# A change to a kernel

A Trainium2 kernel in raw Bass. Each change is traced through the code before it is run; then its result is given, and at the end why.

## The inputs

From the reference program:

~~~python
kernel_name = 'mk_prb_d1_jaxref_r8_335738'
_drawn_inputs = setup_inputs
def setup_inputs(seed: int=0):
    np.random.seed(seed)
    _w = jnp.asarray
    def _L0_attn_setup():
        import jax, jax.numpy as jnp
        import numpy as np
        B, T = (4, 256)
        D_MODEL = 128
        N_HEADS = 8
        HEAD_DIM = 32
        KV_LRANK = 64
        def _orthogonalize_per_head(w):
            chunks = w.reshape(N_HEADS, HEAD_DIM, D_MODEL)
            def ns(m):
                A = m @ m.T
                Bm = 1.5 * jnp.eye(HEAD_DIM, dtype=m.dtype) - 0.5 * A
                return Bm @ m
            return jax.vmap(ns)(chunks).reshape(w.shape)
        key = jax.random.key(seed)
        ks = jax.random.split(key, 6)
        def lin(k, out_dim, in_dim):
            bound = 1.0 / np.sqrt(in_dim)
            return jax.random.uniform(k, (out_dim, in_dim), jnp.float32, -bound, bound)
        Wq = _orthogonalize_per_head(lin(ks[0], N_HEADS * HEAD_DIM, D_MODEL))
        return {'x': jax.random.normal(ks[1], (B, T, D_MODEL), jnp.float32), 'Wq': Wq, 'Wkv_down': lin(ks[2], KV_LRANK, D_MODEL), 'Wk_up': lin(ks[3], N_HEADS * HEAD_DIM, KV_LRANK), 'Wv_up': lin(ks[4], N_HEADS * HEAD_DIM, KV_LRANK), 'Wo': lin(ks[5], D_MODEL, N_HEADS * HEAD_DIM)}
    _L0_attn_in = _L0_attn_setup()
    def _L0_ffn_setup():
        import jax, jax.numpy as jnp
        import numpy as np
        B, T, D, F, E = (4, 256, 128, 512, 8)
        key = jax.random.key(seed)
        k = jax.random.split(key, 7)
        x = jax.random.normal(k[0], (B, T, D), dtype=jnp.float32)
        wr = jax.random.normal(k[1], (D,), dtype=jnp.float32)
        br = jnp.zeros((), dtype=jnp.float32)
        W1 = jax.random.normal(k[2], (E, D, F), dtype=jnp.float32) * 0.02
        b1 = jnp.zeros((E, F), dtype=jnp.float32)
        W2 = jax.random.normal(k[3], (E, F, D), dtype=jnp.float32) * 0.02
        b2 = jnp.zeros((E, D), dtype=jnp.float32)
        return {'x': x, 'wr': wr, 'br': br, 'W1': W1, 'b1': b1, 'W2': W2, 'b2': b2}
    _L0_ffn_in = _L0_ffn_setup()
    _d = {'L0_attn_x': _L0_attn_in['x'], 'L0_attn_Wq': _L0_attn_in['Wq'], 'L0_attn_Wkv_down': _L0_attn_in['Wkv_down'], 'L0_attn_Wk_up': _L0_attn_in['Wk_up'], 'L0_attn_Wv_up': _L0_attn_in['Wv_up'], 'L0_attn_Wo': _L0_attn_in['Wo'], 'L0_ffn_wr': _L0_ffn_in['wr'], 'L0_ffn_br': _L0_ffn_in['br'], 'L0_ffn_W1': _L0_ffn_in['W1'], 'L0_ffn_b1': _L0_ffn_in['b1'], 'L0_ffn_W2': _L0_ffn_in['W2'], 'L0_ffn_b2': _L0_ffn_in['b2']}
    _x0 = _d['L0_attn_x']
    _d['L0_attn_x'] = jax.random.normal(jax.random.fold_in(jax.random.key(seed), 1), (32, 256, 128), dtype=_x0.dtype)
    del _x0
    return _d
def setup_inputs(seed=0):
    import zlib
    import numpy as np
    out = dict(_drawn_inputs(seed))
    spreads = {'L0_ffn_b1': (0.0, 0.8), 'L0_ffn_b2': (0.0, 0.8)}
    factors = {'L0_attn_Wq': 7.008,
     'L0_attn_Wkv_down': 4.32,
     'L0_attn_Wk_up': 6.992,
     'L0_attn_Wv_up': 4.04,
     'L0_attn_Wo': 4.083,
     'L0_ffn_wr': 6.754,
     'L0_ffn_W1': 8.0,
     'L0_ffn_W2': 8.0}
    for name, (base, spread) in spreads.items():
        noise = np.random.default_rng([zlib.crc32(name.encode()), seed]).standard_normal(out[name].shape)
        drawn = base * np.exp(spread * noise) if base else spread * noise
        out[name] = jnp.asarray(drawn.astype(out[name].dtype))
    for name, factor in factors.items():
        out[name] = (out[name] * factor).astype(out[name].dtype)
    return out
~~~

## The kernel

This version passes the check below. Parts that the changes do not touch are left out, as marked.

~~~python
from contextlib import ExitStack
import concourse.bass as bass
from concourse import mybir
P = 128
F32 = mybir.dt.float32
F16 = mybir.dt.float16
I32 = mybir.dt.int32
ALU = mybir.AluOpType
ACT = mybir.ActivationFunctionType
AX = mybir.AxisListType
WS = 16.0
EPS = 1e-5
def attention_moe_block(nc, x, wqT, wkvd, wkupT, wvupT, woT, wr, br, W1, b1T, W2, b2, out):
    B, T, D = x.shape
    HD = 32
    NH = wqT.shape[1] // HD
    R = wkvd.shape[0]
    E, _, F = W1.shape
    NTOK = B * T
    NC = NTOK // P
    SB = 4 * P
    NSB = NTOK // SB
    HG = 4
    NG = NH // HG
    NU = NSB * NG
    UPI = 4
    NIT = NU // UPI
    LEAD = 13
    WSTEP = (8, 10)
    EARLY = len(WSTEP)
    LATE_AT = {2: 7, 3: 9, 4: 10, 5: 11, 6: 12, 7: 13}
    LATE = {u: e for e, u in LATE_AT.items()}
    FC = F // P
    NT = NC + E
    NTC = NT - 1
    NB = 7
    W1E = 2 * F + 8
    WE = W1E + 2 * F
    SCALE = float(HD) ** -0.5
# ... lines 40 to 43 left out
    xsort = nc.dram_tensor("xsort", ((NT + 1) * P, D), F32).ap()
    ysort = nc.dram_tensor("ysort", (NT * P, D), F32).ap()
    wsplit = nc.dram_tensor("wsplit", (E, P, WE // 2), F32).ap()
    with ExitStack() as ctx:
        def sb(name, shape, dt):
            return ctx.enter_context(nc.sbuf_tensor(name, shape, dt))
        def sem(name):
            return ctx.enter_context(nc.semaphore(name))
        acc = sb("acc", [P, NC, D], F32)
        xn_all = sb("xn_all", [P, NC, D], F32)
        wf32 = xn_all[:, :, :].rearrange("p c d -> p (c d)")
        wf = wf32.bitcast(F16)
# ... lines 56 to 71 left out
        ident = sb("ident", [P, P], F32)
        ident16 = sb("ident16", [P, P], F16)
        ones = sb("ones", [P, P], F32)
        wr_s = sb("wr_s", [D, 4], F16)
# ... lines 76 to 78 left out
        b2s = sb("b2s", [P, D], F16)
        pos = sb("pos", [P, NC], I32)
        texp = sb("texp", [P, 88], I32)
        zpos = sb("zpos", [P, E], I32)
# ... lines 83 to 93 left out
        b2_f = prob_f[:, 2432:2432 + D]
        stats = padd_f[:, 0:NC * 6].rearrange("p (c s) -> p c s", s=6)
        lnb = padd_f[:, 384:384 + NC * 6].rearrange("p (s c) -> p s c", c=NC)
        ones16 = padd_f[0:16, 768:768 + SB // 2].bitcast(F16)
        keys, kf, kgt, ef = (padd_f[:, 1024 + 64 * i:1088 + 64 * i] for i in range(4))
# ... lines 99 to 104 left out
        earlier = oT_f[:, 1280:1344].bitcast(F16)
# ... lines 106 to 130 left out
        psum = ctx.enter_context(nc.psum_tensor("psum", [P, 8, 512], F32))
        bank = [psum[:, i, :] for i in range(8)]
# ... lines 133 to 158 left out
        dve_keys = sem("dve_keys")
# ... lines 160 to 165 left out
        pe_key = sem("pe_key")
# ... lines 167 to 173 left out
        act_kh = sem("act_kh")
        dve_ql = sem("dve_ql")
        dve_kl = sem("dve_kl")
        act_v = sem("act_v")
# ... lines 178 to 211 left out
        sp_out = sem("sp_out")
        def experts_of(first, count, engine):
            return nc.values_load_multi_w_load_instructions(
                texp[0:1, first + 2:first + 2 + count], engines=[engine], min_val=0, max_val=E - 1,
                skip_runtime_bounds_check_because="a count of 0 to 8 experts, limited to 7 on the chip")[1]
        block = ctx.enter_context(nc.Block())
        def unit_of(it, k):
            return it * UPI + k
        def four_banks(u, n):
            return isinstance(u, int) and 8 * u + n >= 8 * NU - 12
        def st_bank(u, n):
            return n % 4 if four_banks(u, n) else 2 + n % 2
        @block.sync
        def _(sp):
            def rows_of(dram, chunk, n):
                return dram[chunk * P:(chunk + n) * P, :].rearrange("(b p i) d -> p b i d", p=P, i=2)
            def acc_of(chunk, n):
                return acc[:, chunk:chunk + n, :].rearrange("p (b i) d -> p b i d", i=2)
            for s in range(4):
                sp.dma_start(acc_of(4 * s, 4), rows_of(x_rows, 4 * s, 4)).then_inc(sp_x0[s], 16)
            def load_x(q):
                sp.dma_start(acc_of(q * NC // 4, NC // 4), rows_of(x_rows, q * NC // 4, NC // 4)).then_inc(sp_x[q], 16)
            load_x(1)
            for dst, src in ((wq_f, wqT), (wkvd_f, wkvd), (wkup_f, wkupT), (wvup_f, wvupT),
                             (wo_s[:].rearrange("p g d -> p (g d)"), woT), (b1c[:], b1T),
                             (b2_f[0:E], b2), (b2_f[32:32 + E], b2),
                             (wr_f, wr.rearrange("(p o) -> p o", o=1)), (br_f, br.partition_broadcast(P))):
                sp.dma_start(dst, src).then_inc(sp_small, 16)
            load_x(2)
            load_x(3)
            def load_weights(e):
                sp.dma_start(wstage[e][:, 0:F], W1[e]).then_inc(sp_w[e], 16)
                sp.dma_start(wstage[e][:, F:2 * F].rearrange("p (c d) -> p c d", c=FC),
                             W2[e].rearrange("(c p) d -> p c d", p=P)).then_inc(sp_w[e], 16)
            def store_zeros():
                sp.dma_start(xsort[NC * P:NT * P, :].rearrange("(p n) d -> p (n d)", p=P), zero).then_inc(sp_zero, 16)
            def load_late(e):
                i = e % 2
                if e >= EARLY + 2:
                    sp.wait_ge(dve_lw, e - EARLY - 1)
                sp.dma_start(lraw[i][:, 0:F], W1[e]).then_inc(sp_lw[i], 16)
                sp.dma_start(lraw[i][:, F:2 * F].rearrange("p (c d) -> p c d", c=FC),
                             W2[e].rearrange("(c p) d -> p c d", p=P)).then_inc(sp_lw[i], 16)
            def store_late(e):
                i = e % 2
                sp.wait_ge(dve_lw, e - EARLY + 1)
                sp.dma_start(wsplit[e, :, 0:F], lout[i][:, 0:F]).then_inc(sp_ls[i], 16)
                sp.dma_start(wsplit[e, :, W1E // 2:], lout[i][:, F:2 * F]).then_inc(sp_ls[i], 16)
            def store_weights(e):
                sp.wait_ge(dve_wl, e + 1)
                sp.dma_start(wsplit[e, :, 0:F], wout_f[e][:, 0:F]).then_inc(sp_ws[e], 16)
                sp.dma_start(wsplit[e, :, W1E // 2:], wout_f[e][:, F:2 * F]).then_inc(sp_ws[e], 16)
            def load_max(w, k):
                sp.wait_ge(act_mT, w + 1)
                sp.dma_start(stk[96:97, k % 4, 1, :, :], mT[0:16, :]).then_inc(sp_mrow, 16)
            def load_stack(v, k):
                def part(row, side, src):
                    sp.dma_start(stk[row:row + 32, k % 4, side, :, :], split[:, k % 2, src, :]
                                 ).then_inc(sp_stk[k % 4], 16)
                sp.wait_ge(act_qh, v + 1)
                part(64, 1, 1)
                part(0, 1, 1)
                sp.wait_ge(dve_ql, v + 1)
                part(32, 1, 3)
                sp.wait_ge(act_kh, v + 1)
# ... lines 277 to 280 left out
            def store_out(s, chunk, row):
                sp.wait_ge(dve_out, s + 1)
                sp.dma_start(out_rows[bass.ds(row, SB), :].rearrange("(b p i) d -> p b i d", p=P, i=2),
                             acc[:, bass.ds(chunk, 4), :].rearrange("p (b i) d -> p b i d", i=2)).then_inc(sp_out, 16)
            def load_w2(e):
                g = 4 + e // 2
                sp.wait_ge(pool_scat[g % 2], 128 * (g // 2 + 1))
                if e >= EARLY:
                    sp.wait_ge(sp_ls[e % 2], 32 * ((e - EARLY) // 2 + 1))
                sp.dma_start(wf32[:, e * F:(e + 1) * F], wsplit[e, :, W1E // 2:]).then_inc(sp_wf, 16)
# ... lines 291 to 309 left out
            def body(it, half, first, last):
                for k in range(UPI):
# ... lines 312 to 314 left out
                    if stores:
                        chunk, row = (s * 4, s * SB) if isinstance(s, int) else (sp.snap(s * 4), sp.snap(s * SB))
                    if half == 0 and u == NU // 2 - 1:
                        for par in range(2):
# ... lines 319 to 329 left out
            def load_group(g):
                sp.dma_start(xs[:, 4 * (g % 2):4 * (g % 2) + 4, :],
                             xsort[4 * P * g:4 * P * (g + 1), :].rearrange("(c p) d -> p c d", p=P)
                             ).then_inc(sp_ld[g % 2], 16)
            def store_group(g):
                sp.wait_ge(dve_y, min(4 * g + 4, NTC))
                sp.dma_start(ysort[4 * P * g:4 * P * (g + 1), :].rearrange("(c p) d -> p c d", p=P),
                             ys[:, 4 * (g % 2):4 * (g % 2) + 4, :]).then_inc(sp_st[g % 2], 16)
            def load_w1(t, e):
                if t >= NB:
                    sp.wait_ge(act_h32, t - NB + 1)
                sp.dma_start(w1_f[:, t % NB, :], wsplit[bass.ds(e, 1), :, 0:W1E // 2].squeeze(0)).then_inc(sp_w1[t % NB], 16)
            def first_weights():
                sp.wait_ge(dve_rt, 3)
                ex.extend(experts_of(0, 8, mybir.EngineType.SP))
                for i in range(2):
                    sp.wait_ge(sp_ls[i], 32 * ((E - EARLY) // 2))
                for t in range(NB):
                    load_w1(t, ex[t])
# ... lines 349 to 381 left out
            sp.wait_ge(sp_b1, 16)
            body(0, 0, True, False)
            for it in range(1, NIT // 2):
                body(it, 0, False, False)
            experts()
            body(NIT // 2, 1, True, False)
            with sp.Fori(NIT // 2 + 1, NIT - 1) as it:
                body(it, 1, False, False)
            body(NIT - 1, 1, False, True)
            store_out(NSB - 2, NC - 8, NTOK - 2 * SB)
            for bb in range(2):
                sp.wait_ge(dve_out, NSB + bb)
                first = NC - 4 + 2 * bb
                sp.dma_start(rows_of(out_rows, first, 2), acc_of(first, 2)).then_inc(sp_out, 16)
            sp.wait_ge(sp_out, 16 * (NSB + 1))
        @block.gpsimd
        def _(pool):
            c = [0]
            def step(ins):
                c[0] += 1
                ins.then_inc(pool_const, 1)
                pool.wait_ge(pool_const, c[0])
            step(nc.gpsimd.memset(ident[:], 0.0))
            step(nc.gpsimd.affine_select(out=ident[:], in_=ident[:], compare_op=ALU.not_equal, fill=1.0,
                                         base=0, pattern=[[-1, P]], channel_multiplier=1))
            step(nc.gpsimd.tensor_copy(ident16[:], ident[:]))
            step(nc.gpsimd.memset(ones[:], 1.0))
            step(nc.gpsimd.memset(ones16, 1.0))
# ... lines 410 to 419 left out
            def norm(s):
                pool.wait_ge(dve_ln, s // 4 + 1)
                for ch in (4 * s + 2, 4 * s + 3):
                    ins = nc.gpsimd.tensor_scalar(xn_all[:, ch, :], acc[:, ch, :], lnb[:, 3, ch:ch + 1],
                                                  lnb[:, 4, ch:ch + 1], ALU.mult, ALU.add)
                ins.then_inc(pool_xn, 1)
            def variance(q):
                ch = slice(q * NC // 4, (q + 1) * NC // 4)
                pool.wait_ge(dve_stat, (q + 1) * NC // 4)
                me, m2e, mo, m2o = (stats[:, ch, i] for i in (1, 2, 4, 5))
                TT, TS = nc.gpsimd.tensor_tensor, nc.gpsimd.tensor_scalar
# ... lines 431 to 438 left out
            def router_weights():
                pool.wait_ge(sp_small, 16 * 10)
                step(nc.gpsimd.tensor_copy(wr_i, wr_f))
                step(nc.gpsimd.tensor_copy(wr_c, wr_i))
                step(nc.gpsimd.tensor_scalar(wr_s[:, 0:1], wr_c, WS, None, ALU.mult))
                step(nc.gpsimd.tensor_tensor(wr_d, wr_f, wr_c, ALU.subtract))
                step(nc.gpsimd.tensor_scalar(wr_d, wr_d, WS, None, ALU.mult))
                step(nc.gpsimd.tensor_copy(wr_s[:, 1:2], wr_d))
                step(nc.gpsimd.tensor_tensor(wr_s[:, 2:3], wr_d, wr_s[:, 1:2], ALU.subtract))
# ... lines 448 to 455 left out
            def expert_rows():
                step(nc.gpsimd.memset(sel[:], 0.0))
                for base in (0, -32):
                    step(nc.gpsimd.affine_select(out=sel[:], in_=sel[:], compare_op=ALU.not_equal, fill=WS,
                                                 base=base, pattern=[[-1, E], [0, P]], channel_multiplier=1))
            def scatter_zeros(e):
                nc.gpsimd.indirect_dma_start(
                    out=xsort, out_offset=bass.IndirectOffsetOnAxis(ap=zpos[:, e:e + 1], axis=0),
                    in_=ztile, in_offset=None).then_inc(pool_zero, 16)
            def hidden_low(t, k):
                pool.wait_ge(dve_hh, t + 1)
                nc.gpsimd.tensor_tensor(hl[:, k, :], h32[:, k % 2, :], hh[:, k, :], ALU.subtract).then_inc(pool_hl, 1)
            def hidden_lows():
                with pool.Fori(0, NTC // 4) as it:
                    for k in range(4):
                        hidden_low(it * 4 + k, k)
                for t in range(NTC // 4 * 4, NTC):
                    hidden_low(t, t % 4)
            def scatter(i):
                g, j = i // 8, (i + NC // 2) % NC
                if i % 8 == 0 and g >= 2:
                    pool.wait_ge(pool_scat[g % 2], 128 * (g // 2))
                nc.gpsimd.indirect_dma_start(
                    out=xsort, out_offset=bass.IndirectOffsetOnAxis(ap=pos[:, j:j + 1], axis=0),
                    in_=xn_all[:, j, :], in_offset=None).then_inc(pool_scat[g % 2], 16)
            def gather(s, i):
                if s >= 2 and i == 0:
                    pool.wait_ge(dve_out, s - 1)
                j = 4 * s + i
                nc.gpsimd.indirect_dma_start(
                    out=yg[:, s % 2, i, :], out_offset=None, in_=ysort,
                    in_offset=bass.IndirectOffsetOnAxis(ap=pos[:, j:j + 1], axis=0)
                ).then_inc(pool_g[s % 2], 16)
            for u in range(NU):
# ... lines 490 to 497 left out
                for n in range(8):
# ... lines 499 to 514 left out
                    if n in (0, 1, 3, 5, 7) and 2 <= u < NU // 2:
                        j = 5 * (u - 2) + done
                        done += 1
                        if j < NC:
                            scatter(j)
                    if n % 2 == 1 and u >= NU // 2:
                        gather(u - NU // 2, n // 2)
        @block.scalar
        def _(act):
            n = [0]
            def cast(dst, src, scale):
                n[0] += 1
                nc.scalar.activation(dst, src, ACT.Copy, scale=scale).then_inc(act_cast, 1)
            def norm(s):
                for ch in (4 * s, 4 * s + 1):
                    ins = nc.scalar.activation(xn_all[:, ch, :], acc[:, ch, :], ACT.Identity,
                                               scale=lnb[:, 3, ch:ch + 1], bias=lnb[:, 4, ch:ch + 1])
                ins.then_inc(act_xn, 1)
            def evac(s):
                act.wait_ge(pe_xT, s + 1)
                nc.scalar.activation(xTh[:, s * SB:(s + 1) * SB], bank[2 + s % 3], ACT.Copy).then_inc(act_xTh, 1)
            def expert_weights(e):
                act.wait_ge(sp_w[e], 32)
                nc.scalar.activation(wblk[e][:, :, 0, :], wstage[e].rearrange("p (b n) -> p b n", b=8),
                                     ACT.Copy, scale=WS).then_inc(act_w, 1)
            def q_high(v, k, b=6):
                act.wait_ge(pe_q, v + 1)
                if not isinstance(v, int) or v >= 2:
                    j = (k + 2) % 4
                    act.wait_ge(sp_stk[j], (v - 2 - j) * 24 + 96)
                nc.scalar.activation(split[:, k % 2, 1, :], bank[b], ACT.Copy,
                                     scale=1.0 / WS).then_inc(act_qh, 1)
            def k_high(v, k, b=7):
                act.wait_ge(pe_k, v + 1)
                if not isinstance(v, int) or v >= 2:
                    j = (k + 2) % 4
                    act.wait_ge(sp_stk[j], (v - 2 - j) * 24 + 96)
                nc.scalar.activation(split[:, k % 2, 2, :], bank[b], ACT.Copy,
                                     scale=1.0 / WS).then_inc(act_kh, 1)
            def root(q):
                cols = slice(q * NC // 4, (q + 1) * NC // 4)
                if q < 2:
                    act.wait_ge(dve_var, q + 1)
                else:
                    act.wait_ge(pool_var, q - 1)
                nc.scalar.activation(lnb[:, 2, cols], lnb[:, 1, cols], ACT.Sqrt).then_inc(act_sd, 1)
            def v_copy(v, k):
                act.wait_ge(pe_v, v + 1)
                if not isinstance(v, int) or v >= 4:
                    act.wait_ge(pe_pv, v * 2 - 4 - 2 * (k % 2))
                nc.scalar.activation(vt[:, (k // 2) % 2, 2 * (k % 2):2 * (k % 2) + 2, :].rearrange("p a c -> p (a c)"),
                                     bank[6], ACT.Copy, scale=1.0 / WS).then_inc(act_v, 1)
            def exp(u, n, first):
                act.wait_ge(pe_st, 8 * u + n + 1)
                bb, h = n // 4, n % 4
                if h == 0 and not first:
                    act.wait_ge(pe_pv, 2 * (u - 1) + bb + 1)
                nc.scalar.activation(prob[:, bb, h, :, :].rearrange("p a c -> p (a c)"), bank[st_bank(u, n)],
                                     ACT.Exp, scale=SCALE).then_inc(act_exp, 1)
            def recip(b, par):
                act.wait_ge(pe_pv, b + 1)
                if not isinstance(b, int) or b > 0:
                    act.wait_ge(act_rinv, b)
                nc.scalar.activation(lnl[:], bank[4 + par][:, T:2 * T], ACT.Ln).then_inc(act_ln, 1)
                act.wait_ge(act_ln, b + 1)
                if not isinstance(b, int) or b >= 2:
                    act.wait_ge(dve_on, b - 1)
                nc.scalar.activation(rinv[:, par, :], lnl[:], ACT.Exp, scale=-1.0).then_inc(act_rinv, 1)
            def max_T(w, b=4):
                act.wait_ge(pe_mT, w + 1)
                if not isinstance(w, int) or w > 0:
                    act.wait_ge(sp_mrow, 16 * w)
                nc.scalar.activation(mT[0:16, :], bank[b][:, 0:64].bitcast(F16)[0:16, :],
                                     ACT.Copy).then_inc(act_mT, 1)
            def late_weights(e):
                i = e % 2
                act.wait_ge(sp_lw[i], 32 * ((e - EARLY) // 2 + 1))
                if e >= EARLY + 2:
                    act.wait_ge(sp_ls[i], 32 * ((e - EARLY) // 2))
                else:
                    act.wait_ge(pool_scat[i], 128 * 2)
                nc.scalar.activation(lblk[i][:, :, 0, :], lraw[i].rearrange("p (b n) -> p b n", b=8),
                                     ACT.Copy, scale=WS).then_inc(act_lw, 1)
            def body(it, first, last):
                for k in range(UPI):
                    u = unit_of(it, k)
                    f = first and k == 0
                    late = LATE.get(u) if isinstance(u, int) else None
                    qk = not (last and k >= 1)
                    nxt = not (last and k == 3)
# ... lines 605 to 626 left out
            def hidden_out(t):
                act.wait_ge(pe_h, t + 1)
                if t >= 2:
                    act.wait_ge(pool_hl, t - 1)
                b1 = w1_f[:, t % NB, F:F + FC]
                for fc in range(FC):
                    f = slice(fc * P, (fc + 1) * P)
                    ins = nc.scalar.activation(h32[:, t % 2, f], bank[4 + (t + 2) % 4][:, f], ACT.Relu,
                                               bias=b1[:, fc:fc + 1])
                ins.then_inc(act_h32, 1)
# ... lines 637 to 676 left out
            for e in range(EARLY):
                act.wait_ge(sp_ws[e], 32)
            body(0, True, False)
            for it in range(1, NIT // 2):
                body(it, False, False)
            for bb in range(2):
                recip(NU - 2 + bb, bb)
            for t in range(NTC):
                hidden_out(t)
            body(NIT // 2, True, False)
            with act.Fori(NIT // 2 + 1, NIT - 1) as it:
                body(it, False, False)
            body(NIT - 1, False, True)
            for bb in range(2):
                recip(2 * NU - 2 + bb, bb)
        @block.vector
        def _(dve):
            V = nc.vector
# ... lines 695 to 701 left out
            def step(ins):
                c[0] += 1
                ins.then_inc(dve_keys, 1)
                dve.wait_ge(dve_keys, c[0])
            def statistics(s):
                if s < 4:
                    dve.wait_ge(sp_x0[s], 16)
                else:
                    dve.wait_ge(sp_x[s // 4], 16)
                for ch in range(4 * s, 4 * s + 4):
                    V.bn_stats(stats[:, ch:ch + 1, :], acc[:, ch:ch + 1, :]).then_inc(dve_stat, 1)
            def variance(q):
                ch = slice(q * NC // 4, (q + 1) * NC // 4)
                dve.wait_ge(dve_stat, (q + 1) * NC // 4)
                me, m2e, mo, m2o = (stats[:, ch, i] for i in (1, 2, 4, 5))
                V.tensor_tensor(lnb[:, 5, ch], me, mo, ALU.add).then_inc(dve_stat2, 1)
# ... lines 718 to 725 left out
            def scale_bias(q):
                ch = slice(q * NC // 4, (q + 1) * NC // 4)
                dve.wait_ge(act_sd, q + 1)
                step(V.reciprocal(lnb[:, 3, ch], lnb[:, 2, ch]))
                if q < 2:
                    dve.wait_ge(dve_var, q + 1)
                else:
                    dve.wait_ge(pool_var, q - 1)
                V.scalar_tensor_tensor(lnb[:, 4, ch], lnb[:, 0, ch], -1.0, lnb[:, 3, ch],
                                       ALU.mult, ALU.mult).then_inc(dve_ln, 1)
                dve.wait_ge(dve_ln, q + 1)
            def low_T(s):
                dve.wait_ge(act_xTh, s + 1)
                cols = slice(s * SB, (s + 1) * SB)
                V.tensor_tensor(xTl[:, cols], bank[2 + s % 3], xTh[:, cols], ALU.subtract).then_inc(dve_xTl, 1)
            def low_part(v, k, done, high, idx_h, idx_l, b):
                dve.wait_ge(high, v + 1)
                V.scalar_tensor_tensor(split[:, k % 2, idx_l, :], bank[b], 1.0 / WS,
                                       split[:, k % 2, idx_h, :], ALU.mult, ALU.subtract
                                       ).then_inc(done, 1)
            def q_low(v, k, b=6):
                low_part(v, k, dve_ql, act_qh, 1, 3, b)
            def k_low(v, k, b=7):
                low_part(v, k, dve_kl, act_kh, 2, 0, b)
            def low(dst, src, high, scale):
                V.scalar_tensor_tensor(dst, src, scale, high, ALU.mult, ALU.subtract).then_inc(dve_ws, 1)
            def weight_lows():
                dve.wait_ge(act_cast, 4)
                low(wq_s[:, 1, :], wq_f, wq_s[:, 0, :], WS)
                low(b2s[32:32 + E, :], b2_f[32:32 + E, :], b2s[32:32 + E, :], WS)
                dve.wait_ge(act_cast, 6)
                low(wk_s[:, 1, :], bank[6][:, 0:256], wk_s[:, 0, :], WS)
                low(wv_s[:, 1, :], bank[6][:, 256:512], wv_s[:, 0, :], WS)
            def expert_ids(part):
                if part == 0:
                    dve.wait_ge(pe_key, NSB)
                    step(V.reduce_sum(keys, bank[5][:, 0:6 * NC].rearrange("p (c s) -> p c s", s=6), AX.X))
                    step(V.tensor_scalar(keys, keys, 1.0 / WS, br_f, ALU.mult, ALU.add))
                    step(V.tensor_copy(ki, keys))
# ... lines 765 to 768 left out
                if part == 2:
                    step(V.tensor_copy(ki, kf))
                    step(V.tensor_scalar(ki, ki, E - 1, None, ALU.bitwise_and))
                    step(V.tensor_copy(ef, ki))
                    V.tensor_tensor(oh, ef.unsqueeze(1).broadcast_to([P, E, NC]),
                                    iota_e.unsqueeze(2).broadcast_to([P, E, NC]), ALU.is_equal).then_inc(dve_oh, 1)
            def weights_low(e):
                dve.wait_ge(act_w, e + 1)
                V.scalar_tensor_tensor(wblk[e][:, :, 1, :], wstage[e].rearrange("p (b n) -> p b n", b=8), WS,
                                       wblk[e][:, :, 0, :], ALU.mult, ALU.subtract).then_inc(dve_wl, 1)
            def ranks(part):
# ... lines 780 to 783 left out
                if part == 1:
                    dve.wait_ge(dve_rank, 1)
                    step(V.tensor_copy(upto[:, 1:E + 1], cum[:, :, NC - 1]))
                    step(V.tensor_tensor(n_e, upto[:, 1:E + 1], upto[:, 0:E], ALU.subtract))
                if part == 2:
# ... lines 789 to 801 left out
                if part == 5:
                    dve.wait_ge(dve_rank, 2)
                    step(V.tensor_tensor(cum, cum, off_e.unsqueeze(2).broadcast_to([P, E, NC]), ALU.add))
                if part == 6:
                    step(V.tensor_tensor(cum, cum, oh, ALU.mult))
# ... lines 807 to 809 left out
            def tile_experts(part):
                if part == 0:
                    dve.wait_ge(pe_v, 6)
                    step(V.tensor_tensor(cmp, ct_e.unsqueeze(1).broadcast_to([P, 88, E]),
                                         iota_t.unsqueeze(2).broadcast_to([P, 88, E]), ALU.is_le))
                else:
                    step(V.reduce_sum(tsum, cmp, AX.X))
                    step(V.tensor_scalar(tsum, tsum, float(E - 1), None, ALU.min))
                    V.tensor_copy(texp[:], tsum).then_inc(dve_rt, 1)
            def row_max(w, n, k):
                dve.wait_ge(pe_s, 8 * w + n + 1)
                bb, h = n // 4, n % 4
                col = 4 * h + 2 * bb
                if n == 0 and (not isinstance(w, int) or w >= 2):
                    dve.wait_ge(pe_mT, w - 1)
                V.tensor_reduce(negm[:, k % 2, col:col + 2], bank[n % 2].rearrange("p (a c) -> p a c", a=2),
                                AX.X, ALU.max, negate=True).then_inc(dve_max, 1)
            def normalise(b, par, k, s):
                dve.wait_ge(act_rinv, b + 1)
                if par == 0 and k % 2 == 0 and (not isinstance(s, int) or s >= 2):
                    dve.wait_ge(pe_wo, s - 1)
                V.tensor_tensor(oT[:, (k // 2) % 2, k % 2, par * T:(par + 1) * T], bank[4 + par][:, 0:T],
                                rinv[:, par, :], ALU.mult).then_inc(dve_on, 1)
            def last_experts():
                dve.wait_ge(pool_g[1], (NSB - 2) * 32 + 64)
                a4 = acc[:, NC - 4:NC, :]
                V.scalar_tensor_tensor(a4, yg[:, 1, :, :], 1.0 / (WS * WS), a4, ALU.mult, ALU.add
                                       ).then_inc(dve_part, 1)
            def last_half(bb):
                dve.wait_ge(dve_part, 1)
                dve.wait_ge(pe_wo, NSB + bb)
                a2 = acc[:, NC - 4 + 2 * bb:NC - 2 + 2 * bb, :]
                V.tensor_tensor(a2, bank[7 - bb][:, 0:256].rearrange("p (c d) -> p c d", c=2), a2,
                                ALU.add).then_inc(dve_out, 1)
            def residual(s):
                dve.wait_ge(pe_wo, s + 1)
                a4 = acc[:, bass.ds(s * 4, 4), :]
                V.tensor_tensor(a4, bank[7].rearrange("p (c d) -> p c d", c=4), a4,
                                ALU.add).then_inc(dve_acc, 1)
            def key_add(u, n, heads=1):
                bb, h = n // 4, n % 4
                dve.wait_ge(act_exp, 8 * u + n + 1)
                if n % 4 == 0 or n == 7:
                    if not isinstance(u, int) or u > 0:
                        dve.wait_ge(pe_pv, 2 * (u - 1) + bb + 1)
                hs = slice(h + 1 - heads, h + 1)
                V.tensor_tensor(padd[:, bb, hs], prob[:, bb, hs, 0, :], prob[:, bb, hs, 1, :],
                                ALU.add).then_inc(dve_add, 1)
            def expert_sum(s, par):
                dve.wait_ge(dve_acc, s + 1)
                dve.wait_ge(pool_g[par], (s - par) * 32 + 64)
                a4 = acc[:, bass.ds(s * 4, 4), :]
                V.scalar_tensor_tensor(a4, yg[:, par, :, :], 1.0 / (WS * WS), a4, ALU.mult, ALU.add
                                       ).then_inc(dve_out, 1)
            def late_low(e):
                i = e % 2
                dve.wait_ge(act_lw, e - EARLY + 1)
                V.scalar_tensor_tensor(lblk[i][:, :, 1, :], lraw[i].rearrange("p (b n) -> p b n", b=8), WS,
                                       lblk[i][:, :, 0, :], ALU.mult, ALU.subtract).then_inc(dve_lw, 1)
# ... lines 869 to 908 left out
            def tok_high(t):
                dve.wait_ge(pe_fT, t + 1)
                if t >= 4:
                    dve.wait_ge(pe_h, t - 3)
                V.tensor_copy(fTh[:, t % 4, :], bank[t % 2][:, 0:P]).then_inc(dve_fTh, 1)
            def tok_low(t):
                dve.wait_ge(dve_fTh, t + 1)
                V.tensor_tensor(fTl[:, t % 4, :], bank[t % 2][:, 0:P], fTh[:, t % 4, :], ALU.subtract
                                ).then_inc(dve_fTl, 1)
            def hid_high(t):
                dve.wait_ge(act_h32, t + 1)
                if t >= 4:
                    dve.wait_ge(pe_y, t - 3)
                V.tensor_copy(hh[:, t % 4, :], h32[:, t % 2, :]).then_inc(dve_hh, 1)
            def y_out(t):
                dve.wait_ge(pe_y, t + 1)
                if t % 4 == 0 and t >= 8:
                    dve.wait_ge(sp_st[t // 4 % 2], t // 8 * 16)
                V.reduce_sum(ys[:, t % 8, :], bank[2 + t % 2][:, 0:2 * D].rearrange("p (a d) -> p d a", a=2), AX.X
                             ).then_inc(dve_y, 1)
            def finish_unit(u):
                for bb in range(2):
                    normalise(2 * u + bb, bb, 3, u // 2)
# ... lines 932 to 970 left out
            for n in range(2, LEAD - 8):
                row_max(1, n, 1)
                expert_ids(n - 2)
            body(0, 0, True, False)
            for it in range(1, NIT // 2):
                body(it, 0, False, False)
            key_add(NU // 2 - 1, 7, 2)
            for t in range(2):
                tok_high(t)
                tok_low(t)
            finish_unit(NU // 2 - 1)
            for t in range(NTC):
                if t + 2 < NTC:
                    tok_high(t + 2)
                hid_high(t)
                if t + 2 < NTC:
                    tok_low(t + 2)
                if t >= 2:
                    y_out(t - 2)
            for i in range(2):
                row_max(NU // 2 + 1, LEAD - 8 + i, NU // 2 + 1)
                y_out(NTC - 2 + i)
            body(NIT // 2, 1, True, False)
            with dve.Fori(NIT // 2 + 1, NIT - 1) as it:
                body(it, 1, False, False)
            body(NIT - 1, 1, False, True)
            expert_sum(NSB - 2, 0)
            normalise(2 * NU - 2, 0, 3, NSB - 1)
            last_experts()
            normalise(2 * NU - 1, 1, 3, NSB - 1)
            for bb in range(2):
                last_half(bb)
        @block.tensor
        def _(pe):
            mm = nc.tensor.matmul
            pe.wait_ge(pool_const, 4)
            def split_mm(dst, lh, ll, rh, rl):
                mm(dst, lh, rh, start=True, stop=False)
                mm(dst, lh, rl, start=False, stop=False)
                return mm(dst, ll, rh, start=False, stop=True)
            def proj_q(v, sbv, k, b=6):
                cols, toks = slice(k % 2 * P, (k % 2 + 1) * P), bass.ds(sbv * SB, SB)
                split_mm(bank[b], wq_s[:, 0, cols], wq_s[:, 1, cols], xTh[:, toks], xTl[:, toks]
                         ).then_inc(pe_q, 1)
            def proj_k(v, sbv, k, b=7):
                cols, toks = slice(k % 2 * P, (k % 2 + 1) * P), bass.ds(sbv * SB, SB)
                split_mm(bank[b], wk_s[:, 0, cols], wk_s[:, 1, cols], xTh[:, toks], xTl[:, toks]
                         ).then_inc(pe_k, 1)
            def token_T(s):
                pe.wait_ge(act_xn, s + 1)
                pe.wait_ge(pool_xn, s + 1)
                if s >= 3:
                    pe.wait_ge(dve_xTl, s - 2)
                for i in range(4):
                    ins = nc.tensor.transpose(bank[2 + s % 3][:, i * P:(i + 1) * P], xn_all[:, s * 4 + i, :], ident[:])
                ins.then_inc(pe_xT, 1)
            def token_keys(s):
                pe.wait_ge(dve_xTl, s + 1)
                for c in range(4 * s, 4 * s + 4):
                    toks = slice(c * P, (c + 1) * P)
                    mm(bank[5][:, 6 * c:6 * c + 3], xTh[:, toks], wr_s[:, 0:3], start=True, stop=True)
                    ins = mm(bank[5][:, 6 * c + 3:6 * c + 6], xTl[:, toks], wr_s[:, 0:3], start=True, stop=True)
                ins.then_inc(pe_key, 1)
            def proj_v(v, sbv, k, qdone):
                pe.wait_ge(dve_ql, qdone)
                for i in range(2):
                    t = bass.ds(sbv * SB + (2 * (k % 2) + i) * P, P)
                    ins = split_mm(bank[6][:, i * 256:(i + 1) * 256], xTh[:, t], xTl[:, t],
                                   wv_s[:, 0, :], wv_s[:, 1, :])
                ins.then_inc(pe_v, 1)
            def scores(w, n, k, wslot_round):
                bb, h = n // 4, n % 4
                s = k % 4
                if n == 0:
                    pe.wait_ge(sp_stk[s], wslot_round * 96 + 96)
                if not (isinstance(w, int) and 8 * w + n < 2):
                    pe.wait_ge(dve_max, 8 * w + n - 1)
                for qc in range(2):
                    t0 = bb * T
                    ins = mm(bank[n % 2][:, qc * T:(qc + 1) * T],
                             stk[0:96, s, 1, h, t0 + qc * P:t0 + (qc + 1) * P],
                             stk[0:96, s, 0, h, t0:t0 + T], start=True, stop=True)
                ins.then_inc(pe_s, 1)
            def scores_T(u, n, k):
                bb, h = n // 4, n % 4
                if n == 0:
                    pe.wait_ge(sp_mrow, u * 16 + 16)
                if four_banks(u, n) and 8 * u + n < 8 * NU - 10:
                    pe.wait_ge(dve_max, 8 * NU)
                elif four_banks(u, n):
                    pe.wait_ge(act_exp, 8 * u + n - 3)
                elif not (isinstance(u, int) and 8 * u + n < 2):
                    pe.wait_ge(act_exp, 8 * u + n - 1)
                b = st_bank(u, n)
                for kc in range(2):
                    t0 = bb * T
                    ins = mm(bank[b][:, kc * T:(kc + 1) * T],
                             stk[0:97, k % 4, 0, h, t0 + kc * P:t0 + (kc + 1) * P],
                             stk[0:97, k % 4, 1, h, t0:t0 + T], start=True, stop=True)
                ins.then_inc(pe_st, 1)
            def values(b, k, bb, vdone, mdone=None):
                pe.wait_ge(act_exp, b * 4 + 4)
                pe.wait_ge(act_v, vdone)
                if bb == 0:
                    pe.wait_ge(act_mT, mdone)
                if not isinstance(b, int) or b >= 2:
                    pe.wait_ge(dve_on, b - 1)
                g, sbp = k % 2, (k // 2) % 2
                for kc in range(2):
                    for h in range(HG):
                        mm(bank[4 + bb][h * HD:(h + 1) * HD, 0:T],
                           vt[:, sbp, 2 * bb + kc, (HG * g + h) * HD:(HG * g + h + 1) * HD],
                           prob[:, bb, h, kc, :], start=(kc == 0), stop=(kc == 1))
            def sums(u, bb, late, half):
                if late:
                    pe.wait_ge(dve_add, (u - NU + 2) * 8 + NU - 2 + 4 * bb + 4)
                else:
                    pe.wait_ge(pool_add, u * 4 - NU // 2 + 2 * bb + 2 if half else u * 3 + bb + 2)
                    if bb == 1:
                        pe.wait_ge(dve_add, u + 1)
                for h in range(HG):
                    ins = mm(bank[4 + bb][h * HD:(h + 1) * HD, T:2 * T], ones[:, 0:HD], padd[:, bb, h, :],
                             start=True, stop=True)
                ins.then_inc(pe_pv, 1)
            def transpose_max(w, k, b=4):
                pe.wait_ge(dve_max, 8 * w + 8)
                if not isinstance(w, int) or w > 1:
                    pe.wait_ge(dve_on, 2 * w - 3)
                nc.tensor.transpose(bank[b][:, 0:64].bitcast(F16), negm[:, k % 2, :], ident16[:]).then_inc(pe_mT, 1)
            def last_proj(bb):
                pe.wait_ge(dve_acc, NSB - 1)
                pe.wait_ge(dve_on, 4 * NSB - 1 + bb)
                for tc in (2 * bb, 2 * bb + 1):
                    t = slice(tc * P, (tc + 1) * P)
                    for g in range(NG):
                        ins = mm(bank[7 - bb][:, tc % 2 * P:(tc % 2 + 1) * P], oT[:, 1, g, t], wo_s[:, g, :],
                                 start=(g == 0), stop=(g == NG - 1))
                ins.then_inc(pe_wo, 1)
            def out_proj(s, sbp, kdone):
                pe.wait_ge(dve_kl, kdone)
                pe.wait_ge(dve_on, 4 * s + 4)
                for tc in range(4):
                    t = slice(tc * P, (tc + 1) * P)
                    for g in range(NG):
                        ins = mm(bank[7][:, t], oT[:, sbp, g, t], wo_s[:, g, :], start=(g == 0), stop=(g == NG - 1))
                ins.then_inc(pe_wo, 1)
            def body(it, half, first, last):
                for k in range(UPI):
# ... lines 1119 to 1122 left out
                    sbu = it * 2 + k // 2
                    kdone = u + 4 if qk else (it + 1) * UPI
                    for n in range(8):
                        seam = f and half == 1
                        if n == 0 and qk and not seam:
                            pe.wait_ge(act_v, u + 1)
                            if f:
                                pe.wait_ge(dve_ql, u + 3)
                            proj_q(u + 3, it * 2 + (k + 3) // 2, k + 3)
                        w, wn = (n + LEAD) // 8, (n + LEAD) % 8
# ... lines 1133 to 1136 left out
                        if f and half == 0 and n == 3:
                            pe.wait_ge(dve_oh, 1)
                            mm(bank[5], onesh, oh.rearrange("p e c -> p (e c)"), start=True, stop=True).then_inc(pe_rank, 1)
                        if f and half == 0 and n == 5:
                            pe.wait_ge(dve_rank, 1)
                            mm(bank[5], earlier, oh.rearrange("p e c -> p (e c)"), start=True, stop=True).then_inc(pe_rank, 1)
                        if n == 2 and half == 0 and first and k == 1:
                            pe.wait_ge(dve_rank, 2)
# ... lines 1145 to 1151 left out
                                pe.wait_ge(dve_acc, it * 2 + k // 2 - 1)
                            proj_k(u + 3, it * 2 + (k + 3) // 2, k + 3)
                        if n == 3 and nxt:
                            transpose_max(u + 1, k + 1)
                        if n == 4 and nxt:
                            proj_v(u + 1, it * 2 + (k + 1) // 2, k + 1, kdone)
                        if n == 5 and k % 2 == 1 and not (first and half == 0 and k == 1):
                            out_proj(sbu - 1, (k // 2 + 1) % 2, kdone)
                        if n == 7:
                            values(u * 2, k, 0, sbu * 2 + 1, u + 2 if nxt else u + 1)
                            sums(u, 0, last and k >= 2, half)
            def tok_T(t):
                if t % 4 == 0:
                    pe.wait_ge(sp_ld[t // 4 % 2], t // 8 * 16 + 16)
                nc.tensor.transpose(bank[t % 2][:, 0:P], xs[:, t % 8, :], ident[:]).then_inc(pe_fT, 1)
            def hidden(t):
                pe.wait_ge(sp_w1[t % NB], t // NB * 16 + 16)
                pe.wait_ge(dve_fTl, t + 1)
                for fc in range(FC):
                    dst = bank[4 + (t + 2) % 4][:, fc * P:(fc + 1) * P]
                    hi = w1[:, t % NB, 2 * fc * P:(2 * fc + 1) * P]
                    lo = w1[:, t % NB, (2 * fc + 1) * P:(2 * fc + 2) * P]
                    mm(dst, hi, fTh[:, t % 4, :], start=True, stop=False)
                    mm(dst, hi, fTl[:, t % 4, :], start=False, stop=False)
                    ins = mm(dst, lo, fTh[:, t % 4, :], start=False, stop=True)
                ins.then_inc(pe_h, 1)
            def output(t, e):
                pe.wait_ge(pool_hl, t + 1)
                if t >= 2:
                    pe.wait_ge(dve_y, t - 1)
                k = t % 4
                dst = bank[2 + t % 2]
                for fc in range(FC):
                    hi_lo = w2[:, bass.ds(e * 2 * F + 2 * fc * P, 2 * P)]
                    hi = w2[:, bass.ds(e * 2 * F + 2 * fc * P, P)]
                    f = slice(fc * P, (fc + 1) * P)
                    if fc < FC - 1:
                        mm(dst[:, 0:2 * D], hh[:, k, f], hi_lo, start=(fc == 0), stop=False)
                    mm(dst[:, 0:D], hl[:, k, f], hi, start=False, stop=False)
                mm(dst[:, 0:D], sel[:, bass.ds(e, 1), :].squeeze(1), b2s[:], start=False, stop=False)
                ins = mm(dst[:, 0:2 * D], hh[:, k, f], hi_lo, start=False, stop=True)
                ins.then_inc(pe_y, 1)
            token_T(0)
            token_T(1)
            token_T(2)
            pe.wait_ge(sp_small, 16 * 10)
            mm(bank[6][:, 0:256], wkvd_f, wkup_f, start=True, stop=True)
            mm(bank[6][:, 256:512], wkvd_f, wvup_f, start=True, stop=True).then_inc(pe_fold, 1)
            for s in range(3, NSB):
                token_T(s)
                if s == 3:
                    pe.wait_ge(dve_ws, 4)
                    pe.wait_ge(dve_xTl, 1)
                    proj_k(0, 0, 0)
                    proj_q(0, 0, 0)
                    pe.wait_ge(pool_const, 21)
                if s == 4:
                    pe.wait_ge(dve_kl, 1)
                    proj_k(1, 0, 1)
                    pe.wait_ge(dve_ql, 1)
                    proj_q(1, 0, 1)
                if s == 5:
                    proj_v(0, 0, 0, 2)
                if s == 6:
                    pe.wait_ge(dve_kl, 2)
                    proj_k(2, 1, 2)
                if s == 7:
                    pe.wait_ge(act_v, 1)
                    proj_q(2, 1, 2)
                if s == 14:
                    pe.wait_ge(dve_kl, 3)
                    transpose_max(0, 0, 7)
                token_keys(s - 3)
                if 5 <= s < 13:
                    scores(0, s - 5, 0, 0)
                if s >= 13:
                    scores(1, s - 13, 1, 0)
            for s in range(NSB - 3, NSB):
                token_keys(s)
            for n in range(3, LEAD - 8):
                scores(1, n, 1, 0)
            pe.wait_ge(sp_ones, 64)
            for n in range(2):
                scores_T(0, n, 0)
            body(0, 0, True, False)
            with pe.Fori(1, NIT // 2) as it:
                body(it, 0, False, False)
            pe.wait_ge(dve_rt, 3)
            pe.wait_ge(dve_max, 8 * (NU // 2 - 1) + LEAD + 8)
            tok_T(0)
            tok_T(1)
            values(NU - 1, 3, 1, NU // 2)
            sums(NU // 2 - 1, 1, False, 0)
            hidden(0)
            ex = []
            for t in range(NTC):
                ex += experts_of(t, 1, mybir.EngineType.PE)
                if t + 2 < NTC:
                    tok_T(t + 2)
                if t + 1 < NTC:
                    hidden(t + 1)
                if t == 2:
                    pe.wait_ge(sp_wf, 16 * E)
                if t >= 2:
                    output(t - 2, ex[t - 2])
            u = NU // 2
            pe.wait_ge(act_v, u + 1)
            pe.wait_ge(dve_ql, u + 3)
            pe.wait_ge(act_h32, NTC - 2)
            proj_q(u + 3, (u + 3) // 2, u + 3)
            pe.wait_ge(dve_fTl, NTC - 1)
            scores(u + 1, LEAD - 8, u + 1, (u + 1) // 4)
            output(NTC - 2, ex[NTC - 2])
            pe.wait_ge(dve_fTl, NTC)
            scores(u + 1, LEAD - 7, u + 1, (u + 1) // 4)
            output(NTC - 1, ex[NTC - 1])
            pe.wait_ge(dve_kl, u + 3)
            pe.wait_ge(act_h32, NTC - 1)
            proj_k(u + 3, (u + 3) // 2, u + 3)
            pe.wait_ge(dve_y, NTC)
            body(NIT // 2, 1, True, False)
            with pe.Fori(NIT // 2 + 1, NIT - 1) as it:
                body(it, 1, False, False)
            body(NIT - 1, 1, False, True)
            values(2 * NU - 1, 3, 1, NU)
            sums(NU - 1, 1, True, 1)
            for bb in range(2):
                last_proj(bb)
def kernel(**inputs):
    import numpy as np
    import concourse.bacc as bacc
    from concourse.bass_utils import run_bass_kernel_spmd
    a = {n: np.asarray(v) for n, v in inputs.items()}
    heads, group = 8, 4
    def by_dim(w):
        n = w.shape[1]
        w = w.reshape(heads // group, group, w.shape[0] // heads, n)
        return np.ascontiguousarray(w.transpose(3, 0, 2, 1).reshape(n, -1))
# ... lines 1290 to 1306 left out
    args = [nc.dram_tensor(n, v.shape, mybir.dt.from_np(v.dtype), kind="ExternalInput").ap()
            for n, v in arrays.items()]
    out = nc.dram_tensor("out", a["L0_attn_x"].shape, F32, kind="ExternalOutput").ap()
# ... lines 1310 to 1313 left out
~~~

## The check

Each version is built for the chip and then run in the instruction-level simulator with its race detector on. The run must end, and the outputs must be finite and agree with the reference within bounds. A version can fail by a data race, a semaphore race, a deadlock, NaN or inf, wrong values, a read of memory that it has not written, or a refusal by the build. The simulator fills memory that was never written with NaN and refuses most reads of bytes that still belong to an earlier tile.

## Change 1, to the kernel above

~~~diff
--- before.py
+++ after.py
@@ -1024,6 +1024,9 @@
                 for i in range(4):
                     ins = nc.tensor.transpose(bank[2 + s % 3][:, i * P:(i + 1) * P], xn_all[:, s * 4 + i, :], ident[:])
                 ins.then_inc(pe_xT, 1)
+            def keep_warm(count, dst):
+                for _ in range(count):
+                    mm(dst, ident16[:], ident16[:], start=True, stop=True)
             def token_keys(s):
                 pe.wait_ge(dve_xTl, s + 1)
                 for c in range(4 * s, 4 * s + 4):
@@ -1199,6 +1202,7 @@
             mm(bank[6][:, 256:512], wkvd_f, wvup_f, start=True, stop=True).then_inc(pe_fold, 1)
             for s in range(3, NSB):
                 token_T(s)
+                keep_warm(24 if s == 3 else 5, bank[5][:, 6 * NC:6 * NC + P])
                 if s == 3:
                     pe.wait_ge(dve_ws, 4)
                     pe.wait_ge(dve_xTl, 1)
@@ -1230,6 +1234,8 @@
                 token_keys(s)
             for n in range(3, LEAD - 8):
                 scores(1, n, 1, 0)
+            pe.wait_ge(dve_ql, 3)
+            keep_warm(36, bank[6][:, 0:P])
             pe.wait_ge(sp_ones, 64)
             for n in range(2):
                 scores_T(0, n, 0)
~~~

### Trace

1. The diff, in order.
 - Hunk 1 defines `keep_warm(count, dst)`: `count` matmuls of `ident16` by `ident16` into `dst`, each `start=True, stop=True`, with no increment.
 - Hunk 2 calls it after every `token_T(s)`, s = 3..15: 24 matmuls at s = 3, otherwise 5, into `bank[5][:, 6 * NC:6 * NC + P]`.
 - Hunk 3 adds `pe.wait_ge(dve_ql, 3)` and 36 matmuls into `bank[6][:, 0:P]`, before `pe.wait_ge(sp_ones, 64)`.

2. Shapes. x is (32, 256, 128), so NTOK = 8192, NC = 64, SB = 512, NSB = 16. Bank 5's slice is columns 384..511, ending exactly at the bank's 512 fp32 columns. Both operands are fp16 [128, 128] in SBUF, and the output is fp32 [128, 128] in one PSUM bank. The Trainium skill's PSUM page limits one matmul output to one bank and trn2 matmul output to fp32; both hold.

3. Is `ident16` written before its first read? Pool's `step` calls write `ident`, `ident`, `ident16`, `ones`, counting `pool_const` 1 to 4 with a self-wait each. PE begins with `pe.wait_ge(pool_const, 4)`, so the copy at count 3 is complete. Its later reader, `transpose_max`, uses it unchanged.

4. Bank 5 bytes. `token_keys(s)` writes columns 6c..6c+5 for c = 4s..4s+3. For s = 0 that is 0..23, for s = 8 it is 192..215, for s = 15 it is 360..383. None meets 384..511. Does `start=True` damage a key? It clears written bits across the bank, but leaves data. Every key matmul is itself `start=True, stop=True`, so no later one needs to accumulate on a cleared bit, and each key matmul already clears its predecessors' bits. No loss there.

5. Bank 5 collision with a reader. The printed reader is `expert_ids(0)`, behind `dve.wait_ge(pe_key, NSB)`, that is 16. Trip s = 3 issues 24 matmuls then `token_keys(0)`; s = 9 issues 5 then `token_keys(6)`; s = 15 issues 5 then `token_keys(12)`. `token_keys(13..15)` follow the loop, so count 16 comes after the last bank 5 matmul. The skill's tensor page has matmuls start and complete in program order, so that increment covers the untagged ones too. Bank 5's next write is the rank matmul, after `pe.wait_ge(dve_oh, 1)`, and it writes with `start=True`. `evac` and `low_T` read banks 2..4, `row_max` banks 0 and 1. This closes on `dve.wait_ge(pe_key, NSB)`.

6. Does a warm matmul split an open accumulation group? At each call the preceding instructions are four transposes into banks 2..4, and the following ones open fresh groups. `split_mm` groups in banks 6 and 7 run unbroken. None is split.

7. Bank 6 contents before hunk 3: the fold (`pe.wait_ge(dve_ws, 4)` before reuse), `proj_q(0)` at s = 3, `proj_q(1)` at s = 4, `proj_v(0)` at s = 5, and `proj_q(2)` at s = 7 after `pe.wait_ge(act_v, 1)`. The last data are q for v = 2. ACT reads them in `q_high`, incrementing `act_qh`; DVE's `q_low` waits on `act_qh` at 3, reads the bank and increments `dve_ql` to 3. The new wait therefore covers both readers, and no collision remains.

8. What follows in bank 6? `body(0)` at n = 0 waits `act_v` 1 and `dve_ql` 3, then runs `proj_q(3)`, whose first matmul is `start=True` over all 512 columns. The identity values are overwritten before `pe_q` reaches 4, so neither q engine can read them. `values` and `sums` use banks 4 and 5, with their own starts.

9. Can the earlier wait hang? It asks for the same count that `body(0)` asks for, but now ahead of `scores_T(0, 0)` and `scores_T(0, 1)`. Its visible producers need `pe_q` 3, issued at s = 7, and `sp_stk[0]` 96, already needed by `scores(0, ...)` from s = 5. The call to `q_low(2)` falls in left-out DVE lines. A hang would require it to stand behind a score that comes from those two `scores_T`; nothing printed shows such a dependence, and `row_max(1, 2..4)` gets its scores before the wait. A fourth increment needs `proj_q(3)`, so count 3 is unambiguous.

10. Weighing. The added work writes only dead columns or a drained bank. The riskiest new access is the write to bank 6, closed by `pe.wait_ge(dve_ql, 3)` together with `q_low` waiting on `act_qh`. The residual doubt is the unprinted place of `q_low(2)`. The forecast is a pass.

Verdict before the run: it passes the check (chance of passing: 93 in 100).

### Result

The version passed the check. It also gave the right result on a Trainium2 chip.

## Why change 1 passed

A near version failed with a data race:

~~~text
PsumBankConflict: PSUM bank conflict (core 0): PE WRITE(psum) and the earlier DVE READ(psum) both use PSUM bank 5, partitions 0-31, and nothing orders them: the earlier instruction is DVE instruction #132 and engine PE is only synchronized with DVE instructions through #131.
Prior Instruction I-4206 : DVE TensorReduce wait:S[pe_key]>=16 out=[dt.float32@padd_set+1024:[[2048, 128], [1, 64]]] in=[dt.float32@psum_set+2560:[[4096, 128], [6, 64], [1, 6]]] op=AluOpType.add axis=AxisListType.X  update:S[dve_keys]++1
[cut]
~~~

From that version to this one:

~~~diff
--- before.py
+++ after.py
@@ -1025,7 +1025,7 @@
                     ins = nc.tensor.transpose(bank[2 + s % 3][:, i * P:(i + 1) * P], xn_all[:, s * 4 + i, :], ident[:])
                 ins.then_inc(pe_xT, 1)
-            def keep_warm(count):
+            def keep_warm(count, dst):
                 for _ in range(count):
-                    mm(bank[5][:, 6 * NC:6 * NC + P], ident16[:], ident16[:], start=True, stop=True)
+                    mm(dst, ident16[:], ident16[:], start=True, stop=True)
             def token_keys(s):
                 pe.wait_ge(dve_xTl, s + 1)
@@ -1203,5 +1203,5 @@
             for s in range(3, NSB):
                 token_T(s)
-                keep_warm(24 if s == 3 else 5)
+                keep_warm(24 if s == 3 else 5, bank[5][:, 6 * NC:6 * NC + P])
                 if s == 3:
                     pe.wait_ge(dve_ws, 4)
@@ -1235,5 +1235,6 @@
             for n in range(3, LEAD - 8):
                 scores(1, n, 1, 0)
-            keep_warm(36)
+            pe.wait_ge(dve_ql, 3)
+            keep_warm(36, bank[6][:, 0:P])
             pe.wait_ge(sp_ones, 64)
             for n in range(2):
~~~

The easiest place to break was the 36-matmul run after the last `token_keys`. At that point `pe_key` has reached 16, so DVE may start `V.reduce_sum(keys, bank[5][:, 0:6 * NC]...)`.

The near version sent those 36 matmuls to bank 5 with no wait that covers this read: the last wait on DVE before them, `dve_max` 11 in `scores(1, 4)`, is met by `row_max(1, 2)`, which DVE issues just before `expert_ids(0)`. Its message shows DVE #132 waiting for `pe_key`>=16 and reading psum from element 2560, which is 5 × 512, bank 5. PE is synchronized only through #131. The part of the message shown does not name the PE instruction. It is one of the 36, because the calls with counts 24 and 5 precede the increments that bring `pe_key` to 16, and the kernel without warm matmuls passed. Disjoint columns (384..511 against 0..383) do not help: by the message and the PSUM page, conflict goes by bank and quadrant.

This version sends the 36 to `bank[6][:, 0:P]` behind `pe.wait_ge(dve_ql, 3)`. The last data there are from `proj_q(2, 1, 2)`. `q_low` waits on `act_qh`, reads the bank and then raises `dve_ql`, so both readers are done. The next writer, `proj_q(3)`, starts with `start=True` over all 512 columns. The calls that still use bank 5 are ordered before its reader by `pe_key`. The kernel before the change had no such write: its rank matmul waits for `dve_oh`.

The trace in hindsight. Steps 5 and 7 decided it: the drain of bank 5 through `pe_key` 16, and of bank 6 through `dve_ql` 3.

Step 6 is false in "At each call the preceding instructions are four transposes into banks 2..4": the 36-call follows `scores(1, 3)` and `scores(1, 4)`, matmuls into banks 1 and 0. Those are closed groups (`start=True, stop=True`), so its conclusion stands.

Step 9 rested on the unprinted place of `q_low(2)`; the pass shows no hang there. Step 5's "next write is the rank matmul" and step 8's `proj_q(3)` lean partly on left-out body lines. The other numbers recount correctly.

To carry over. When filler matmuls are added into a PSUM bank, check every engine that may still be reading that bank and quadrant at each call site, not just whether the columns are unused, and find the wait that shows the last reader finished.
